# A change to a kernel

A Trainium2 kernel in Tile for eight cores. Each change is traced through the code before it is run; then its result is given, and at the end why.

## The inputs

From the reference program:

~~~python
kernel_name = 'mk_seq_preln_d1_jaxref_r8_ccb9d7'
~~~

The reference program's inputs, by name, type and shape, before any split over the cores:

~~~text
L0_attn_x: bfloat16 [4, 256, 256]
L0_attn_wq: bfloat16 [2048, 256]
L0_attn_wk: bfloat16 [512, 256]
L0_attn_wv: bfloat16 [512, 256]
L0_attn_wo: bfloat16 [256, 2048]
L0_ffn_W1: bfloat16 [1024, 256]
L0_ffn_W2: bfloat16 [256, 1024]
L0_ffn_W3: bfloat16 [1024, 256]
~~~

## The kernel

This version passes the check below.

~~~python
import itertools
import numpy as np
import ml_dtypes
import concourse.bass as bass
from concourse import mybir
from concourse.libnrt import PhysicalAddress
from concourse.replica_groups import get_dma_mask_from_physical, logical_to_physical_core_id
BF = mybir.dt.bfloat16
F32 = mybir.dt.float32
AF = mybir.ActivationFunctionType
ALU = mybir.AluOpType
def input_shard_spec():
    g = ("core_b", "hbm")
    every = ("core_a", "core_b", "hbm")
    return {
        "L0_attn_x": ("core_a", None, None),
        "L0_attn_wq": (g, None),
        "L0_attn_wk": (g, None),
        "L0_attn_wv": (g, None),
        "L0_attn_wo": (None, g),
        "L0_ffn_W1": (every, None),
        "L0_ffn_W2": (every, None),
        "L0_ffn_W3": (every, None),
    }
def _hadamard(n):
    h = np.ones((1, 1), np.float32)
    while h.shape[0] < n:
        h = np.block([[h, h], [h, -h]])
    return h
def _constants():
    bf = ml_dtypes.bfloat16
    c = {}
    pos = np.arange(256, dtype=np.float64)
    inv = 1.0 / 10000.0 ** (np.arange(0, 128, 2, dtype=np.float64) / 128)
    ang = np.concatenate([inv, inv])[:, None] * pos[None, :]
    c["trig"] = np.concatenate([np.cos(ang), np.sin(ang)], axis=1)
    h8 = _hadamard(8)
    mix = np.zeros((32, 4, 2, 8, 32), np.float32)
    for g in range(2):
        for al in range(4):
            for a in range(8):
                mix[:, al, g, a, :] = h8[a, 2 * al + g] * np.eye(32) / 32.0
    fold = np.zeros((128, 144), np.float32)
    for r in range(8):
        for p in range(16):
            for twice in range(2):
                fold[16 * r + p, 64 * twice + 32 * (r // 4) + p + 16] = 1.0
    c["late"] = np.concatenate([mix.reshape(128, 512), _hadamard(128), fold, fold / 4.0], axis=1)
    diff = pos[None, :] - pos[:128, None]
    masks = np.zeros((8, 128, 1024), np.float64)
    for core in range(8):
        for h in range(4):
            lam = 2.0 ** (-8.0 * (4 * (core % 4) + h + 1) / 16)
            masks[core, :, 256 * h:256 * h + 256] = np.where(diff >= 0, np.exp(-lam * np.maximum(diff, 0)), 0.0)
    c["mask"] = masks
    return {k: np.ascontiguousarray(v).astype(bf) for k, v in c.items()}
def kernel(tc, ins, outs):
    nc = tc.nc
    consts = {k: nc.inline_tensor(v, name="kc_" + k) for k, v in _constants().items()}
    pid = nc.sync.partition_id()
    groups = [list(range(8))]
    x_in = ins["L0_attn_x"]
    out_rows = outs[0].rearrange("b s d -> (b s) d")
    with (
        tc.sbuf_pool(name="sb", bufs=1) as sb,
        tc.psum_pool(name="ps", bufs=1) as ps,
    ):
        def S(shape, dt, name):
            return sb.tile(shape, dt, name=name)
        ring = itertools.cycle(range(6))
        def P(shape, dt, name, bank=None):
            bank = next(ring) if bank is None else bank
            return ps.tile(shape, dt, name=name, tag=f"bank{bank}", bufs=1)
        x_sb = [S([128, 2, 256], BF, f"x_sb{b}") for b in range(2)]
        xp = [S([128, 2, 256], BF, f"xp{b}") for b in range(2)]
        part = [S([128, 2, 256], BF, f"part{b}") for b in range(2)]
        parts = [S([128, 2, 256], BF, f"parts{b}") for b in range(2)]
        fino = [S([128, 128], BF, f"fino{b}") for b in range(2)]
        fin = [[S([128, 2, 256], BF, f"fin{b}{pair}") for pair in range(2)] for b in range(2)]
        ident_t = S([128, 128], BF, "ident")
        ident = ident_t[:]
        trig_t = S([128, 2, 256], BF, "trig")
        trig = trig_t[:]
        late = S([128, 928], BF, "late")
        mix = late[:, 0:512].rearrange("p (g c) -> p g c", g=2)
        had = late[:, 512:640]
        fold = late[:, 640:784]
        fold4 = late[:, 784:928]
        core_t = S([128, 1024], BF, "core_t")
        mask = core_t[:].rearrange("p (h c) -> p h c", h=4)
        wq = S([128, 4, 256], BF, "wq")
        wk = S([128, 256], BF, "wk")
        wv = S([128, 256], BF, "wv")
        wo = S([128, 2, 512], BF, "wo")
        w1 = S([128, 256], BF, "w1")
        w3 = S([128, 256], BF, "w3")
        w2 = S([128, 2, 128], BF, "w2")
        agi = S([128, 512], BF, "agi")
        ag = S([128, 8, 512], BF, "ag")
        ag2 = S([128, 8, 256], BF, "ag2")
        hid = [S([128, 8, 64], BF, f"hid{b}") for b in range(2)]
        xc2 = [S([128, 256], BF, f"xc2{b}") for b in range(2)]
        dg = [S([128, 64], BF, f"dg{b}") for b in range(2)]
        agi2 = S([128, 256], BF, "agi2")
        half = S([128, 4], F32, "half")
        warm = S([128, 128], BF, "warm")
        wqT = S([128, 2, 4, 128], BF, "wqT")
        wkT = S([128, 2, 128], BF, "wkT")
        wvT = S([128, 2, 128], BF, "wvT")
        woT = S([128, 4, 256], BF, "woT")
        xnT = S([128, 2, 512], BF, "xnT")
        ET = mybir.EngineType
        with (
            tc.collective(
                replica_groups=groups, shared_outs=[t[:] for t in (ag, ag2, *xp, *parts, *fin[0], *fin[1])], sems=9
            ) as cc,
            tc.manual_schedule(engines={ET.PE, ET.Activation, ET.DVE, ET.Pool, ET.SP}),
        ):
            sems = iter(cc.sems)
            def send(dst, src, **kw):
                sem = next(sems)
                inc = cc.remote_dma_broadcast_einops(dst, src, remote_sem=sem, **kw)
                cc.wait_inc(sem, inc, acquire=[dst])
            pending = {}
            def send_piece(key, dsts, piece, src, last, **kw):
                if key not in pending:
                    pending[key] = [next(sems), 0]
                pending[key][1] += cc.remote_dma_broadcast_einops(piece, src, remote_sem=pending[key][0], **kw)
                if last:
                    cc.wait_inc(*pending[key], acquire=[d[:] for d in dsts])
            nc.vector.memset(warm[:], 0.0)
            for b in range(2):
                nc.vector.memset(xc2[b][64:128], 0.0)
                nc.vector.memset(dg[b][64:128], 0.0)
            nc.vector.memset(wk[:, 0:1], 0.0)
            nc.vector.memset(half[:], -0.5)
            for t in (*fin[0], *fin[1]):
                nc.vector.memset(t[:], 0.0)
            nc.sync.dma_start(out=x_sb[0][:], in_=x_in[0].rearrange("(h p) d -> p h d", p=128))
            nc.scalar.dma_start(out=wk[:], in_=ins["L0_attn_wk"][:, :])
            nc.scalar.preload_act_table_set("silu_and_others")
            wq_in = ins["L0_attn_wq"].rearrange("(h e) d -> e h d", e=128)
            for hp in range(2):
                nc.sync.dma_start(out=wq[:, 2 * hp:2 * hp + 2], in_=wq_in[:, 2 * hp:2 * hp + 2])
            nc.sync.dma_start(out=x_sb[1][:], in_=x_in[1].rearrange("(h p) d -> p h d", p=128))
            nc.sync.dma_start(out=wv[:], in_=ins["L0_attn_wv"][:, :])
            for c in range(2):
                nc.sync.dma_start(out=trig_t[:, c], in_=consts["trig"][:, 256 * c:256 * c + 256])
            my_mask = consts["mask"][bass.ds(pid, 1)].rearrange("o p c -> (o p) c")
            for c in (slice(0, 512), slice(512, 1024)):
                nc.sync.dma_start(out=core_t[:, c], in_=my_mask[:, c])
            nc.gpsimd.memset(ident, 1.0)
            nc.gpsimd.affine_select(
                out=ident, in_=ident, pattern=[[-1, 128]], compare_op=ALU.is_equal, fill=0.0, base=0,
                channel_multiplier=1,
            )
            nc.gpsimd.dma_start(out=w1[:], in_=ins["L0_ffn_W1"][:, :])
            nc.gpsimd.dma_start(out=w3[:], in_=ins["L0_ffn_W3"][:, :])
            nc.gpsimd.dma_start(
                out=w2[:], in_=ins["L0_ffn_W2"].rearrange("d (a g p) -> (d a) g p", g=2, p=128)
            )
            nc.gpsimd.dma_start(out=late[:], in_=consts["late"][:, :])
            for k in range(2):
                nc.sync.dma_start(out=wo[:, k], in_=ins["L0_attn_wo"][128 * k:128 * k + 128, :])
            spin_t = P([128, 512], F32, "spin", bank=6)
            def spin(n, cols=128):
                for _ in range(n):
                    nc.tensor.matmul(spin_t[:, 0:cols], warm[:], warm[:, 0:cols], start=True, stop=True)
            mv_t = S([128, 4, 2], F32, "mv")
            ve_t, rs_t, rsq_t = [S([128, 4], F32, n) for n in ("ve", "rs", "rsq")]
            ln = []
            for b in range(2):
                two = slice(2 * b, 2 * b + 2)
                ln.append(dict(
                    st=S([128, 2, 6], F32, f"st{b}"), mv=mv_t[:, two], rs=rs_t[:, two], rs2=rsq_t[:, two],
                    xn=S([128, 2, 256], BF, f"xn{b}"), nm=S([128, 1], F32, f"nm{b}"),
                ))
            def ln1_stats(b, hs=(0, 1)):
                t = ln[b]
                for h in hs:
                    nc.vector.bn_stats(out=t["st"][:, h, :], in_=x_sb[b][:, h, :])
            def ln1_aggr(b, h):
                t = ln[b]
                nc.vector.bn_aggr(out=t["mv"][:, h, :], in_=t["st"][:, h, :])
            def ln1_mean(b):
                junk = S([128, 256], BF, f"junk{b}")
                nc.scalar.activation(
                    junk[:], x_sb[b][:, 1, :], AF.Identity, scale=-1.0 / 256, accum_out=ln[b]["nm"][:]
                )
            def ln1_scales():
                nc.gpsimd.tensor_scalar(out=ve_t[:], in0=mv_t[:, :, 1], scalar1=1e-5, scalar2=None, op0=ALU.add)
                nc.gpsimd.tensor_tensor(out=rs_t[:], in0=ve_t[:], in1=half[:], op=ALU.pow)
                nc.gpsimd.tensor_tensor(out=rsq_t[:], in0=rs_t[:], in1=rs_t[:], op=ALU.mult)
            def ln1_center(b):
                t = ln[b]
                nc.vector.tensor_scalar(
                    out=t["xn"][:, 0, :], in0=x_sb[b][:, 0, :], scalar1=t["mv"][:, 0, 0:1], scalar2=None,
                    op0=ALU.subtract,
                )
                mean, op = (t["nm"][:], ALU.add) if b == 0 else (t["mv"][:, 1, 0:1], ALU.subtract)
                nc.vector.tensor_scalar(
                    out=t["xn"][:, 1, :], in0=x_sb[b][:, 1, :], scalar1=mean, scalar2=None, op0=op
                )
            def x_transpose(b, pX):
                for h in range(2):
                    for dh in range(2):
                        nc.tensor.transpose(
                            pX[dh][:, 128 * h:128 * h + 128], ln[b]["xn"][:, h, 128 * dh:128 * dh + 128], ident
                        )
            kr = [S([128, 2, 256], BF, f"kr{b}") for b in range(2)]
            qr = [S([128, 2, 4, 256], BF, f"qr{b}") for b in range(2)]
            kk = [S([128, 2, 256], BF, f"kk{b}") for b in range(2)]
            qq = [S([128, 4, 256], BF, f"qq{b}") for b in range(2)]
            v = [S([128, 2, 128], BF, f"v{b}") for b in range(2)]
            def proj_k(b):
                pk = P([128, 256], F32, f"pk{b}")
                for dh in range(2):
                    nc.tensor.matmul(
                        pk[:], wkT[:, dh], xnT[:, dh, 256 * b:256 * b + 256], start=dh == 0, stop=dh == 1
                    )
                nc.scalar.copy(kk[b][:, 0], pk[:])
                nc.scalar.copy(kk[b][0:64, 1], pk[64:128])
                nc.scalar.mul(kk[b][64:128, 1], pk[0:64], -1.0)
            def proj_q(b, hp):
                proj_q_out(b, hp, proj_q_mm(b, hp))
            def proj_q_mm(b, hp):
                pq = P([128, 2, 256], F32, f"pq{b}{hp}")
                for u in range(2):
                    for dh in range(2):
                        nc.tensor.matmul(
                            pq[:, u], wqT[:, dh, 2 * hp + u], xnT[:, dh, 256 * b:256 * b + 256],
                            start=dh == 0, stop=dh == 1,
                        )
                return pq
            def proj_q_out(b, hp, pq):
                nc.scalar.copy(qq[b][:, 2 * hp:2 * hp + 2], pq[:])
            def proj_v(b):
                pv = P([128, 2, 128], F32, f"pv{b}")
                for jt in range(2):
                    for dh in range(2):
                        c = 256 * b + 128 * jt
                        nc.tensor.matmul(
                            pv[:, jt], xnT[:, dh, c:c + 128], wvT[:, dh], start=dh == 0, stop=dh == 1
                        )
                return pv
            def proj_v_out(b, pv):
                for jt in range(2):
                    nc.scalar.mul(v[b][:, jt], pv[:, jt], ln[b]["rs2"][:, jt:jt + 1])
            kcs = [[S([128, 2, 256], BF, f"k{n}{b}") for n in "cs"] for b in range(2)]
            def rope_k(b):
                kc, ks = kcs[b]
                for m in range(2):
                    for n in range(2):
                        nc.vector.tensor_tensor(out=kcs[b][n][:, m], in0=kk[b][:, m], in1=trig[:, n], op=ALU.mult)
                nc.vector.tensor_tensor(out=kr[b][:, 0], in0=kc[:, 0], in1=ks[:, 1], op=ALU.subtract)
                nc.vector.tensor_tensor(out=kr[b][:, 1], in0=kc[:, 1], in1=ks[:, 0], op=ALU.add)
            def rope_q(b, hp, n, eng):
                u = slice(2 * hp, 2 * hp + 2)
                eng.tensor_tensor(
                    out=qr[b][:, n, u], in0=qq[b][:, u], in1=trig[:, n:n + 1, :].to_broadcast([128, 2, 256]),
                    op=ALU.mult,
                )
            p0 = [S([128, 4, 256], BF, f"p0{b}") for b in range(2)]
            p1 = [S([128, 4, 128], BF, f"p1{b}") for b in range(2)]
            oT = [S([128, 4, 256], BF, f"oT{b}") for b in range(2)]
            s0 = {}
            def scores_mm(b, hp, bank=None, ns=(0, 1)):
                u = slice(2 * hp, 2 * hp + 2)
                if 0 in ns:
                    s0[b, hp] = P([128, 2, 256], F32, f"s0{b}{hp}", bank=bank)
                for n in ns:
                    nc.tensor.matmul(s0[b, hp][:], kr[b][:, n, 0:128], qr[b][:, n, u], start=n == 0, stop=n == 1)
            def scores_mask(b, hp):
                u = slice(2 * hp, 2 * hp + 2)
                nc.vector.tensor_tensor(out=p0[b][:, u], in0=s0[b, hp][:], in1=mask[:, u], op=ALU.mult)
            def scores_late(b):
                s1 = P([128, 4, 128], F32, f"s1{b}")
                for n in range(2):
                    nc.tensor.matmul(
                        s1[:], kr[b][:, n, 128:256], qr[b][:, n, :, 128:256], start=n == 0, stop=n == 1
                    )
                if b == 0:
                    s1c = S([128, 4, 128], BF, f"s1c{b}")
                    nc.scalar.copy(s1c[:], s1[:])
                    return lambda: nc.gpsimd.tensor_tensor(out=p1[b][:], in0=s1c[:], in1=mask[:, :, 0:128], op=ALU.mult)
                else:
                    for u in (slice(0, 2), slice(2, 4)):
                        nc.vector.tensor_tensor(out=p1[b][:, u], in0=s1[:, u], in1=mask[:, u, 0:128], op=ALU.mult)
            po = {}
            def values_a(b, hps=(0, 1)):
                for hp in hps:
                    po[b, hp] = P([128, 2, 256], F32, f"po{b}{hp}")
                    nc.tensor.matmul(
                        po[b, hp][:], v[b][:, 0], p0[b][:, 2 * hp:2 * hp + 2], start=True, stop=False
                    )
            def values_b(b, hps=(0, 1)):
                for hp in hps:
                    nc.tensor.matmul(
                        po[b, hp][:, :, 128:256], v[b][:, 1], p1[b][:, 2 * hp:2 * hp + 2], start=False, stop=True
                    )
            def values_out(b):
                if b == 0:
                    for h in range(4):
                        nc.scalar.copy(oT[b][:, h], po[b, h // 2][:, h % 2])
                else:
                    nc.scalar.copy(oT[b][:, 0:2], po[b, 0][:])
                    nc.vector.tensor_copy(oT[b][:, 2:4], po[b, 1][:])
            py = {}
            def out_proj_mm(b, t, hs):
                n = 1 + t
                for c in range(n):
                    cols = slice(256 // n * c, 256 // n * (c + 1))
                    if 0 in hs:
                        py[b, t, c] = P([128, 256 // n], F32, f"py{b}{t}{c}")
                    for h in hs:
                        nc.tensor.matmul(
                            py[b, t, c][:], oT[b][:, h, 128 * t:128 * t + 128], woT[:, h, cols],
                            start=h == 0, stop=h == 3,
                        )
            def out_proj(b, t, hs=range(4)):
                out_proj_mm(b, t, hs)
                rs = ln[b]["rs"][:, t:t + 1]
                if t == 0:
                    nc.vector.tensor_scalar(out=part[b][:, t], in0=py[b, t, 0][:], scalar1=rs, scalar2=None, op0=ALU.mult)
                else:
                    nc.vector.tensor_scalar(
                        out=part[b][:, t, 0:128], in0=py[b, t, 0][:], scalar1=rs, scalar2=None, op0=ALU.mult
                    )
                    nc.scalar.mul(part[b][:, t, 128:256], py[b, t, 1][:], rs)
            def exchange(b, t):
                send(parts[b][:, t], part[b][:, t], rearrange="R (S p) f -> S (R p) f")
            w2v = ag2[:].rearrange("p r (a d) -> p r a d", a=8)
            xcT = [S([128, 2, 64], BF, f"xcT{b}") for b in range(2)]
            xn2T = [S([128, 2, 64], BF, f"xn2T{b}") for b in range(2)]
            px = [None, None]
            gates = {}
            def fold_x(b):
                px[b] = P([128, 256], F32, f"px{b}", bank=tail["px"][b])
                for t in range(2):
                    nc.tensor.matmul(
                        px[b][:], fold4[:, 16 - 16 * t:144 - 16 * t], xp[b][:, t], start=t == 0, stop=False
                    )
            def fold_in(b):
                for t in range(2):
                    nc.tensor.matmul(
                        px[b][:], fold[:, 16 - 16 * t:144 - 16 * t], parts[b][:, t], start=False, stop=t == 1
                    )
            ln2_t = []
            for b in range(2):
                ln2_t.append((
                    S([128, 6], F32, f"st2{b}"), S([128, 2], F32, f"mv2{b}"), S([128, 1], F32, f"rv2{b}"),
                    xc2[b], dg[b],
                ))
            def ln2_stats(b):
                nc.vector.bn_stats(out=ln2_t[b][0][:], in_=px[b][:])
            def ln2_aggr(b):
                nc.vector.bn_aggr(out=ln2_t[b][1][:], in_=ln2_t[b][0][:])
            rs2 = [S([128, 1], F32, f"rs2{b}") for b in range(2)]
            def ln2_root(b):
                _, mv2, rv2, _, _ = ln2_t[b]
                nc.vector.tensor_scalar(out=rv2[:], in0=mv2[:, 1:2], scalar1=1e-5, scalar2=None, op0=ALU.add)
                nc.gpsimd.tensor_tensor(out=rs2[b][:], in0=rv2[:], in1=half[:, 0:1], op=ALU.pow)
            def ln2_center(b):
                _, mv2, _, xc2, _ = ln2_t[b]
                nc.scalar.activation(xc2[0:64], px[b][0:64], AF.Identity, bias=mv2[0:64, 0:1], scale=-1.0)
            def ln2_diag(b):
                nc.vector.tensor_scalar(
                    out=dg[b][0:64], in0=ident[0:64, 0:64], scalar1=rs2[b][0:64], scalar2=None, op0=ALU.mult
                )
            def ln2_turn(b, plain):
                xc2, dg = ln2_t[b][3:5]
                key = "pC" if plain else "pN"
                if key not in gates:
                    gates[key] = P([128, 2, 2, 64], F32, key, bank=tail[key])
                pN = gates[key][:, b]
                for dh in range(2):
                    nc.tensor.matmul(
                        pN[:, dh], xc2[:, 128 * dh:128 * dh + 128], ident[:, 0:64] if plain else dg[:],
                        start=True, stop=True,
                    )
            def ln2_turned(b, plain):
                dst, src = (xcT if plain else xn2T)[b][:], gates["pC" if plain else "pN"][:, b]
                if plain:
                    nc.scalar.mul(dst, src, -1.0)
                else:
                    nc.vector.tensor_scalar(out=dst, in0=src, scalar1=-1.0, scalar2=None, op0=ALU.mult)
            def ffn_up(b, n, some=range(8)):
                src = (xn2T, xcT)[n][b]
                width = 4 if b or n else 8
                for a in some:
                    if a % width == 0:
                        pg = P([128, width, 64], F32, f"pg{b}{n}{a}", bank=tail["pg"][b][n][a // width])
                        for lo in range(0, width, 4):
                            gates[b, n, a + lo] = pg[:, lo:lo + 4]
                    for dh in range(2):
                        c = 256 * n + 128 * dh
                        nc.tensor.matmul(
                            gates[b, n, a // 4 * 4][:, a % 4], ag[:, a, c:c + 128], src[:, dh],
                            start=dh == 0, stop=dh == 1,
                        )
            sg = [S([128, 8, 64], BF, f"sg{b}") for b in range(2)]
            def ffn_silu(b, lo, hi):
                nc.scalar.activation(sg[b][:, lo:hi], gates[b, 0, lo], AF.Silu)
            lin = [S([128, 8, 64], BF, f"lin{b}") for b in range(2)]
            def ffn_lin(b, lo, copy):
                copy(lin[b][:, lo:lo + 4], gates[b, 1, lo])
            def ffn_mix(b, lo, hi):
                nc.vector.tensor_tensor(
                    out=hid[b][:, lo:hi], in0=sg[b][:, lo:hi], in1=lin[b][:, lo:hi], op=ALU.mult
                )
            xr = [S([128, 128], F32, f"xr{b}") for b in range(2)]
            def keep_x(b):
                for c in range(2):
                    some = slice(64 * c, 64 * c + 64)
                    nc.scalar.copy(xr[b][some], px[b][some, 128 * c:128 * c + 128])
            pf = {}
            def ffn_down(b):
                pf[b] = P([128, 4, 32], F32, f"pf{b}", bank=tail["pf"][b])
                for a in range(8):
                    for c in range(2):
                        nc.tensor.matmul(
                            pf[b][64 * c:64 * c + 64], hid[b][:, a], w2v[:, 4 * c:4 * c + 4, a, :],
                            start=a == 0, stop=a == 7,
                        )
            def ffn_out(b):
                nc.vector.scalar_tensor_tensor(
                    out=fino[b][:], in0=pf[b][:].rearrange("p r d -> p (r d)"), scalar=rs2[b][:], in1=xr[b][:],
                    op0=ALU.mult, op1=ALU.add,
                )
            def gather():
                recv = [next(sems) for _ in range(2)]
                for arm in tc.SwitchCoreId([ET.Pool], n=128):
                    rank = arm.logical % 8
                    to = PhysicalAddress.from_phys(
                        logical_to_physical_core_id(arm.logical - rank, arm.node_id_4), node_id=arm.node_id_4
                    )
                    mask = get_dma_mask_from_physical(arm.pa.phys, to.phys)
                    lanes = [1 << k for k in range(16) if mask >> k & 1]
                    for b in range(2):
                        moves = []
                        for c in range(2):
                            for pair in range(2):
                                for t in range(2):
                                    p = 64 * c + 32 * pair + 16 * t
                                    dst = fin[b][pair][16 * rank:16 * rank + 16, t, 128 * c:128 * c + 128]
                                    moves.append(bass.RemoteDMATransfer(
                                        dma_engine_mask=lanes[len(moves)], srcs=[fino[b][p:p + 16]],
                                        dsts=[bass.Dst(dst, rid=to.rid, pnc=to.pnc, write_sem=recv[b].sem)],
                                    ))
                        cc.remote_dma_fused(moves)
                    for b in range(2):
                        if rank == 0:
                            cc.wait_inc(recv[b], 64, acquire=[t[:] for t in fin[b]])
            def store(b):
                for pair in range(2):
                    base = 512 * pair + 256 * b
                    queue = nc.scalar if b == 0 and pair == 1 else nc.sync
                    queue.dma_start(
                        out=out_rows[base:base + 256].rearrange("(h p) d -> p h d", p=128), in_=fin[b][pair][:]
                    )
            spin(21)
            ln1_mean(0)
            ln1_stats(0, [0])
            ln1_aggr(0, 0)
            ln1_center(0)
            pK = P([128, 2, 128], BF, "pK")
            pT = [P([128, 2, 2, 128], BF, f"pT{hp}") for hp in range(2)]
            def turn_wq(hp):
                for dh in range(2):
                    for u in range(2):
                        nc.tensor.transpose(
                            pT[hp][:, dh, u, :], wq[:, 2 * hp + u, 128 * dh:128 * dh + 128], ident
                        )
            turn_wq(0)
            for dh in range(2):
                nc.tensor.transpose(pK[:, dh, :], wk[:, 128 * dh:128 * dh + 128], ident)
            nc.scalar.copy(wkT[:], pK[:])
            pX = [P([128, 256], BF, f"pX0{dh}") for dh in range(2)]
            x_transpose(0, pX)
            ln1_stats(0, [1])
            ln1_stats(1, [0])
            ln1_aggr(0, 1)
            nc.scalar.copy(xnT[:, 0, 0:256], pX[0][:])
            nc.vector.tensor_copy(xnT[:, 1, 0:256], pX[1][:])
            nc.scalar.copy(wqT[:, :, 0:2], pT[0][:])
            ln1_stats(1, [1])
            turn_wq(1)
            nc.scalar.copy(wqT[:, 0, 2:4], pT[1][:, 0])
            proj_k(0)
            ln1_aggr(1, 0)
            ln1_aggr(1, 1)
            ln1_center(1)
            pq00 = proj_q_mm(0, 0)
            pX1 = P([128, 2, 256], BF, "pX1")
            x_transpose(1, [pX1[:, 0], pX1[:, 1]])
            nc.scalar.copy(xnT[:, :, 256:512], pX1[:])
            nc.vector.tensor_copy(wqT[:, 1, 2:4], pT[1][:, 1])
            pVW = P([128, 6, 128], BF, "pVW", bank=7)
            def turn_ffn(w, at):
                for dh in range(2):
                    nc.tensor.transpose(pVW[:, at + dh], w[:, 128 * dh:128 * dh + 128], ident)
            turn_ffn(wv, 0)
            proj_q_out(0, 0, pq00)
            proj_q(0, 1)
            turn_ffn(w1, 2)
            turn_ffn(w3, 4)
            proj_k(1)
            proj_q(1, 0)
            proj_q(1, 1)
            ln1_scales()
            for b in range(2):
                send_piece(
                    "x", xp, xp[b][:], x_sb[b][:], b == 1, rearrange="R (S p) t f -> S (R p) t f"
                )
            rope_k(0)
            rope_q(0, 0, 0, nc.vector)
            rope_q(0, 0, 1, nc.vector)
            rope_q(0, 1, 0, nc.vector)
            rope_q(0, 1, 1, nc.gpsimd)
            scores_mm(0, 0)
            nc.scalar.copy(wvT[:], pVW[:, 0:2])
            pO = P([128, 4, 2, 128], BF, "pO", bank=6)
            for h in range(4):
                for k in range(2):
                    nc.tensor.transpose(pO[:, h, k], wo[:, k, 128 * h:128 * h + 128], ident)
            nc.scalar.copy(agi[:], pVW[:, 2:6].rearrange("p a c -> p (a c)"))
            scores_mm(0, 1)
            rope_k(1)
            rope_q(1, 0, 0, nc.vector)
            rope_q(1, 1, 0, nc.vector)
            scores_mask(0, 0)
            rope_q(1, 0, 1, nc.gpsimd)
            late0_mask = scores_late(0)
            pv0 = proj_v(0)
            rope_q(1, 1, 1, nc.gpsimd)
            scores_mm(1, 0)
            pv1 = proj_v(1)
            send(ag[:], agi[:], repeat="R p f -> S p R f")
            late0_mask()
            proj_v_out(0, pv0)
            scores_mask(0, 1)
            scores_mm(1, 1, bank=7, ns=[0])
            values_a(0, [0])
            scores_mm(1, 1, ns=[1])
            proj_v_out(1, pv1)
            scores_mask(1, 0)
            scores_mask(1, 1)
            scores_late(1)
            values_a(0, [1])
            nc.scalar.copy(woT[:, 0:2], pO[:, 0:2].rearrange("p h k c -> p h (k c)"))
            nc.scalar.copy(woT[:, 2:4], pO[:, 2:4].rearrange("p h k c -> p h (k c)"))
            values_b(0)
            values_out(0)
            values_a(1)
            values_b(1, [0])
            out_proj_mm(0, 0, [0])
            values_b(1, [1])
            values_out(1)
            y = [next(ring) for _ in range(6)]
            tail = dict(
                px=[y[0], y[1]], pN=y[2], pC=7, pg=[[[y[3]], [y[4], 6]], [[y[4], y[0]], [y[5], 6]]], pf=[7, y[2]],
            )
            out_proj(0, 0, [1, 2, 3])
            exchange(0, 0)
            out_proj(0, 1)
            exchange(0, 1)
            out_proj(1, 0)
            exchange(1, 0)
            out_proj(1, 1)
            exchange(1, 1)
            fold_x(0)
            fold_in(0)
            ln2_stats(0)
            ln2_aggr(0)
            pM = P([128, 256], F32, "pM", bank=7)
            for g in range(2):
                nc.tensor.matmul(pM[:], w2[:, g], mix[:, g], start=g == 0, stop=g == 1)
            wm = S([128, 256], BF, "wm")
            nc.scalar.copy(wm[:], pM[:])
            ln2_center(0)
            ln2_root(0)
            fold_x(1)
            fold_in(1)
            ln2_stats(1)
            pH = P([128, 256], F32, "pH", bank=6)
            nc.tensor.matmul(pH[:], had, wm[:], start=True, stop=True)
            nc.scalar.copy(agi2[:], pH[:])
            send(ag2[:], agi2[:], repeat="R p f -> S p R f")
            ln2_turn(0, True)
            ln2_turned(0, True)
            ln2_diag(0)
            ln2_aggr(1)
            ln2_turn(0, False)
            ln2_root(1)
            ln2_center(1)
            ln2_turned(0, False)
            keep_x(0)
            ffn_up(0, 1)
            ln2_turn(1, True)
            ffn_up(0, 0, range(7))
            ln2_diag(1)
            ln2_turned(1, True)
            ffn_lin(0, 0, nc.scalar.copy)
            ffn_lin(0, 4, nc.vector.tensor_copy)
            ln2_turn(1, False)
            ffn_up(0, 0, range(7, 8))
            ln2_turned(1, False)
            for lo in (0, 4):
                ffn_silu(0, lo, lo + 4)
                ffn_mix(0, lo, lo + 4)
            ffn_up(1, 1)
            ffn_lin(1, 0, nc.scalar.copy)
            ffn_lin(1, 4, nc.vector.tensor_copy)
            ffn_up(1, 0)
            ffn_silu(1, 0, 4)
            ffn_silu(1, 4, 8)
            keep_x(1)
            ffn_down(0)
            ffn_mix(1, 0, 4)
            ffn_mix(1, 4, 8)
            ffn_out(0)
            ffn_down(1)
            ffn_out(1)
            gather()
            store(0)
            store(1)
~~~

## The check

Each version is built for the chip and then run in the instruction-level simulator with its race detector on. The run must end, and the outputs must be finite and agree with the reference within bounds. A version can fail by a data race, a semaphore race, a deadlock, NaN or inf, wrong values, a read of memory that it has not written, or a refusal by the build. The simulator fills memory that was never written with NaN and refuses most reads of bytes that still belong to an earlier tile. Tile gives a tile its slot at its first write; tiles of one tag take their slots in the order in which the code first writes them, while other ready work may be reordered; a deadlock over slots is found when the kernel is built.

## Change 1, to the kernel above

~~~diff
--- before.py
+++ after.py
@@ -134,8 +134,6 @@
                 nc.vector.memset(dg[b][64:128], 0.0)
             nc.vector.memset(wk[:, 0:1], 0.0)
             nc.vector.memset(half[:], -0.5)
-            for t in (*fin[0], *fin[1]):
-                nc.vector.memset(t[:], 0.0)
             nc.sync.dma_start(out=x_sb[0][:], in_=x_in[0].rearrange("(h p) d -> p h d", p=128))
             nc.scalar.dma_start(out=wk[:], in_=ins["L0_attn_wk"][:, :])
             nc.scalar.preload_act_table_set("silu_and_others")
@@ -160,6 +158,11 @@
                 out=w2[:], in_=ins["L0_ffn_W2"].rearrange("d (a g p) -> (d a) g p", g=2, p=128)
             )
             nc.gpsimd.dma_start(out=late[:], in_=consts["late"][:, :])
+            def clear(b, pair):
+                nc.gpsimd.memset(fin[b][pair][:], 0.0)
+            clear(0, 0)
+            clear(0, 1)
+            clear(1, 0)
             for k in range(2):
                 nc.sync.dma_start(out=wo[:, k], in_=ins["L0_attn_wo"][128 * k:128 * k + 128, :])
             spin_t = P([128, 512], F32, "spin", bank=6)
@@ -508,6 +511,7 @@
             proj_q(1, 0)
             proj_q(1, 1)
             ln1_scales()
+            clear(1, 1)
             for b in range(2):
                 send_piece(
                     "x", xp, xp[b][:], x_sb[b][:], b == 1, rearrange="R (S p) t f -> S (R p) t f"
~~~

### Trace

1. Hunk by hunk.
   - Hunk 1 deletes the DVE loop that zeroed `fin[0][0]`, `fin[0][1]`, `fin[1][0]` and `fin[1][1]`.
   - Hunk 2 defines `clear(b, pair)` as a `nc.gpsimd.memset` of one whole `fin[b][pair]` and calls it for (0,0), (0,1), (1,0) after the `late` load.
   - Hunk 3 calls `clear(1, 1)` after `ln1_scales()`, before the `"x"` pieces are sent.
   - No PSUM bank, semaphore object, tag or shape changes.

2. Coverage. The old loop ran over `(*fin[0], *fin[1])`, four tiles of [128, 2, 256]. The new calls give (0,0), (0,1), (1,0) and (1,1): four calls, each tile once, all 128 partitions. `store(b)` reads `fin[b][pair][:]` on every core, while `cc.wait_inc(recv[b], 64, ...)` runs only under `if rank == 0`. Ranks 1 to 7 therefore read only what the memset wrote, and every byte of that is written. No NaN is left over.

3. Legality. The operand is a bf16 SBUF tile, and the Trainium skill lists `memset` among GpSimd's operations and forbids it only PSUM. `ident` is already a bf16 tile filled by `memset` on the same engine. `clear` closes over `fin`, defined near the top, and is itself defined before its first call; the call in hunk 3 is in the same function scope. The tiles have distinct names and keep their size, so space does not move.

4. Does a removed DVE block leave something on that engine uncovered? The remaining memsets write `warm`, `xc2`, `dg`, `wk[:, 0:1]` and `half`. None reads `fin`. `ln1_scales` reads `half` on Pool, written by DVE: a cross-engine dependency Tile tracks through the tile, as before. The `wk` load still follows the DVE write to its first column by tracking.

5. The real question: can a peer's gather write reach rank 0's `fin` before rank 0's Pool memset lands? The destination is `fin[b][pair][16 * rank:16 * rank + 16, t, 128 * c:128 * c + 128]` on rank 0, and no local tracker on rank r sees rank 0's memset. An ordering chain across cores is needed. The old one went through DVE; that route is gone, so a Pool chain must replace it.

6. Follow the latest one, `clear(1, 1)`. Next Pool compute in program order is `rope_q(0, 1, 1, nc.gpsimd)`, writing `qr[0][:, 1, 2:4]` over 128 partitions. Then:
   - `scores_mm(0, 1)` on PE reads that `qr` slice, so it waits for Pool.
   - `scores_mask(0, 1)`, `values_a(0, [1])`, `values_out(0)`, `out_proj(0, 0, [1, 2, 3])` follow by data.
   - `exchange(0, 0)` sends `part[0][:, 0]` to all peers.
   - Rank r's `fold_in(0)` reads `parts[0]` after its acquire, then `ln2_stats`, `ln2_root`, `ffn_out(0)`, and `gather` reads `fino[0]`.

   For b = 1, `fino[1]` passes likewise through `fold_in(1)`, which needs rank 0's `part[1]`, whose `qr[1]` has Pool producers `rope_q(1, 0, 1, ...)` and `rope_q(1, 1, 1, ...)`, later still.

7. Does completion of `rope_q` imply completion of the memset? The Trainium skill's GPSIMD page warns that consecutive Pool instructions are no barrier between the eight cores. It also says that each core takes N+1 only after its own share of N, and that an instruction completes when all eight cores are done. Both instructions span 128 partitions, so a completed `rope_q` means every core has finished its share of the memset. The hazard named there is a read of another core's partitions, which `rope_q` does not make. The earlier three clears sit further ahead and are covered by the same chain.

8. Could rank 0's own gather write overtake? Its fused DMA reads `fino[0]`, which uses `rs2[0]` from the Pool `pow` in `ln2_root(0)`, again later on Pool; DVE waits for that result. The `store` reads depend on the tracked memset and, on rank 0, on the acquire of `fin[b]`.

9. Could the added Pool work make a cycle? The memsets read nothing and wait on no remote semaphore. They stand before the first send and only delay it. `ln1_scales` still waits on DVE aggregates, which do not depend on any `fin`. Nothing waits backwards.

10. The order of the `send` calls is untouched, so `next(sems)` still yields x, ag, four exchanges, ag2 and two receive semaphores: nine, matching `sems=9`. Increments and `wait_inc` targets are unchanged, so no semaphore can be met differently.

11. Weighing. The riskiest new access is `clear(1, 1)` against peers' writes into rank 0's `fin[1][1]`; it is closed by `rope_q(0, 1, 1, nc.gpsimd)` feeding `scores_mm(0, 1)` and so the exchange every peer needs before gathering. What `tc.collective` does for readiness is not printed, but the chain does not need it. The forecast is a pass.

Verdict before the run: it passes the check (chance of passing: 88 in 100).

### Result

The version passed the check.

## Why change 1 passed

A near version failed with a data race:

~~~text
concourse.bass_interp.WorkerRaceCondition: Worker process crashed during simulation: 1 (exit code 1)
Worker 1 raised bass_rust.RaceCondition: Multi-core race on fin10_114: prior op issued by core 0, current op issued by core 4 (detected on core 0)
WRITE(fin10_114) without proper synchronization with prior op WRITE(fin10_114) which is core 0 Pool instruction #22, but this WRITE is only synchronized with core 0 Pool instructions through #21.
Prior Instruction I-401 :  PL Memset out=[dt.bfloat16@fin10_114_set:[[512, 128], [1, 512]]] mode=Const constant=0  update:S[Pool_88]++1 layer=timed_kernel
[cut]
~~~

From that version to this one:

~~~diff
--- before.py
+++ after.py
@@ -163,4 +163,5 @@
             clear(0, 0)
             clear(0, 1)
+            clear(1, 0)
             for k in range(2):
                 nc.sync.dma_start(out=wo[:, k], in_=ins["L0_attn_wo"][128 * k:128 * k + 128, :])
@@ -541,5 +542,4 @@
             send(ag[:], agi[:], repeat="R p f -> S p R f")
             late0_mask()
-            clear(1, 0)
             proj_v_out(0, pv0)
             scores_mask(0, 1)
~~~

`fin[b][pair]` on core 0 is zeroed by core 0's Pool and later written by peers in `gather()`. A peer is ordered behind a zeroing only through an ordering chain across cores, for instance by receiving data that core 0 computed after that memset finished.

The last clear, `clear(1, 1)`, was the easiest to break. `rope_q(0, 1, 1, nc.gpsimd)` follows it on Pool and writes `qr[0][:, 1, 2:4]`. `scores_mm(0, 1)` reads that, and the chain runs on to `part[0]`, `exchange(0, 0)` and each peer's `fold_in(0)`, before any `fino` exists. The three earlier clears lie ahead of it on the same queue.

The near version put `clear(1, 0)` after `late0_mask()`. That multiply feeds `values_b(0)`, and is likely the Pool #21 of the message. The next Pool compute is the `pow` in `ln2_root(0)`. Its `rs2[0]` feeds only core 0's own output and is never sent before the gather. Core 4 was therefore ordered through #21 but not behind the memset, #22, on `fin10`. Moving the call up to the `late` load puts it ahead of all three Pool `rope_q` calls and `late0_mask()`.

The rule comes from the code's dataflow and the message.

On a chip. No chip run of this version is shown, and a pass in the simulator leaves that open.

The trace in hindsight. The forecast was right. Steps 5 to 7 decided it: they asked for a cross-core chain, found it through `rope_q(0, 1, 1, nc.gpsimd)`, and checked that its completion covers the memset, both operands starting at partition 0 and spanning 128. Recounted: four tiles, four clears; semaphores 1 + 1 + 4 + 1 + 2 = 9. The pass settles, in the simulator, the doubt about peers' writes. Step 11 left the readiness handling of `tc.collective` aside as not printed; the near version's message shows that it does not cover a late clear by itself.

To carry over. When the zeroing of a buffer that peers write remotely is moved to another engine or place, look for a later compute instruction on that engine whose result reaches every peer before it writes; a later instruction whose result stays local gives no order by itself.
